# A change to a kernel

A Trainium2 kernel in Tile. Each change is traced through the code before it is run; then its result is given, and at the end why.

## The inputs

The reference program's inputs, by name, type and shape:

~~~text
L0_attn_hidden_states: float32 [2, 1024, 512]
L0_attn_Wq: float32 [512, 1024]
L0_attn_Wk: float32 [512, 1024]
L0_attn_Wv: float32 [512, 2048]
L0_attn_Wg: float32 [512, 2048]
L0_attn_Ws: float32 [512, 1024]
L0_attn_Wo: float32 [2048, 512]
L0_attn_g_norm_weight: float32 [128]
L0_ffn_w_router: float32 [2, 512]
L0_ffn_w_fc: float32 [2, 2048, 512]
L0_ffn_w_proj: float32 [2, 512, 2048]
~~~

## The kernel

This version passes the check below. Parts that the changes do not touch are left out, as marked.

~~~python
from contextlib import ExitStack
import concourse.bass as bass
import concourse.tile as tile
from concourse.ap import dram_disjoint_views
from concourse import mybir
from concourse.bass import ts
from concourse.masks import make_identity
from concourse._compat import with_exitstack
F32 = mybir.dt.float32
AF = mybir.ActivationFunctionType
ALU = mybir.AluOpType
AX = mybir.AxisListType
P = 128
B, T, D = 2, 1024, 512
NT = B * T // P
NBLK = B * T // 512
DC = D // P
# ... lines 18 to 20 left out
H, DK, DV, M = 16, 64, 128, 64
HG = 4
NG = H // HG
NPR = HG // 2
NC = T // P
# ... lines 26 to 28 left out
ROW = D + 4
NOTOK = 1 << 20
# ... lines 31 to 51 left out
):
    nc = tc.nc
    PSUM = bass.MemoryType.PSUM
    const = ctx.enter_context(tc.tile_pool(name="const", bufs=1))
    large = ctx.enter_context(tc.tile_pool(name="large", bufs=11))
    sums = ctx.enter_context(tc.tile_pool(name="sums", bufs=6))
    wpool = ctx.enter_context(tc.tile_pool(name="wq", bufs=1))
    work = ctx.enter_context(tc.tile_pool(name="work", bufs=2))
    small = ctx.enter_context(tc.tile_pool(name="small", bufs=3))
    ps2 = ctx.enter_context(tc.tile_pool(name="ps2", bufs=2, space=PSUM))
    ps1 = ctx.enter_context(tc.tile_pool(name="ps1", bufs=1, space=PSUM))
    def token_rows(ph):
        return [large_tile([P, 4, ROW], f"x{ph}_{blk}") for blk in range(NBLK)]
    def large_tile(shape, name):
        return large.tile(shape, F32, tag="big", name=name)
    def sum_tile(shape, name):
        return sums.tile(shape, F32, tag="sum", name=name)
    rows = token_rows(0)
    wrow = wpool.tile([P, P, DC, NE], F32, tag="wq", name="wrow")
# ... lines 71 to 83 left out
    causal = const.tile([P, NPR, P], F32, tag="causal", name="causal")
# ... lines 85 to 94 left out
    eps = const.tile([P, 1], F32, tag="eps", name="eps")
    nc.gpsimd.memset(eps, EPS)
    warm = const.tile([P, 1], F32, tag="warm", name="warm")
    nc.scalar.activation(warm, eps, AF.Sqrt)
    strict = const.tile([P, P], F32, tag="strict", name="strict")
    nc.gpsimd.tensor_tensor(strict, causal[:, 0, :], ident, ALU.subtract)
    wd = const.tile([P, DC, P], F32, tag="wd", name="wd")
    nc.vector.tensor_tensor(
        wd, wrow[:, :, :, 0].rearrange("p q c -> p c q"),
        wrow[:, :, :, 1].rearrange("p q c -> p c q"), ALU.subtract,
    )
    wd = wd.rearrange("p c q -> p (c q)")
    toki = const.tile([P, NT], mybir.dt.int32, tag="toki", name="toki")
    nc.gpsimd.iota(toki, pattern=[[P, NT]], base=0, channel_multiplier=1)
    tokid = const.tile([P, NT], F32, tag="tokid", name="tokid")
    nc.gpsimd.tensor_copy(tokid, toki)
    tili = const.tile([P, NT], mybir.dt.int32, tag="tili", name="tili")
    nc.gpsimd.iota(tili, pattern=[[P, NT]], base=0, channel_multiplier=0)
    tile0 = const.tile([P, NT], F32, tag="tile0", name="tile0")
    nc.gpsimd.tensor_copy(tile0, tili)
    def number_tokens(rows, blk, to):
        nc.gpsimd.tensor_copy(
            rows[blk][:, :, ROW - 1 : ROW].bitcast(mybir.dt.int32),
            toki[:, ts(to, 4)].unsqueeze(2),
# ... lines 119 to 127 stand in the diff
    nc.vector.tensor_scalar(gnh, gn, 0.5, None, ALU.mult)
    sk_st = const.tile([P, NPR, 2 * M], F32, tag="sk", name="sk")
    sv_st = const.tile([P, NPR, 2 * DV], F32, tag="sv", name="sv")
    nc.gpsimd.memset(sk_st, 0.0)
    nc.gpsimd.memset(sv_st, 0.0)
    sloti = work.tile([P, 2 * P], mybir.dt.int32, tag="e", name="sloti")
    nc.gpsimd.iota(sloti, pattern=[[1, 2 * P]], base=0, channel_multiplier=0)
    slot = work.tile([P, 2 * P], F32, tag="uT", name="slot")
    nc.gpsimd.tensor_copy(slot, sloti)
    xs = tc.dram_tile([NE * REGION, ROW], F32, name="xs")
    xs_views = dram_disjoint_views(xs, NT + NE)
# ... lines 139 to 144 stand in the diff
        return t
    def layernorm_T(src, xT, b, ph):
        for blk in range(2 * b, 2 * b + 2):
            xT[blk] = large_tile([P, DC, 512], f"xnT{ph}_{blk}")
            for j in range(4):
                nm = f"{ph}_{blk}_{j}"
                x = work.tile([P, D], F32, tag="xr", name=f"xr{nm}")
                nc.sync.dma_start(out=x, in_=src[ts(x1_block(blk) * 4 + j, P), :])
                st = small.tile([P, 6], F32, tag="bnst", name=f"bnst{nm}")
                nc.vector.bn_stats(st, x)
                mv = small.tile([P, 2], F32, tag="mv", name=f"mv{nm}")
# ... lines 156 to 159 left out
                nc.vector.tensor_scalar(x, x, mv[:, 0:1], rstd, ALU.subtract, ALU.mult)
                tp = ps1.tile([P, DC, P], F32, tag="tr", name=f"ln{nm}")
                for dc in range(DC):
                    nc.tensor.transpose(tp[:, dc, :], x[:, ts(dc, P)], ident)
                nc.scalar.copy(xT[blk][:, :, ts(j, P)], tp)
                yield
    A_TAGS = ("kET", "v", "sg", "msk")
    OP_TAGS = ((ps2, "at"), (ps2, "at"), (ps1, "ok"), (ps1, "ov"))
    def small_t(shape, tag, name, dt=F32, bufs=2):
        return small.tile(shape, dt, tag=tag, name=name, bufs=bufs)
    def load_expert(src, e, ck, name):
        t = large_tile([P, src.shape[2]], name)
        nc.sync.dma_start(
            out=t, in_=src[bass.ds(e * NHQ + ck, 1), :, :].rearrange("o p f -> p (o f)")
        )
        return t
    class Mixture:
        def __init__(self, ph, plan, split):
            self.ph, self.rows, self.split = ph, None, split
# ... lines 179 to 206 left out
        def rank(self, n):
# ... lines 208 to 223 left out
            V.tensor_tensor(r0, tokid[:, g], rp[:, 0:n], ALU.subtract)
            V.scalar_tensor_tensor(r1, rp[:, 0:n], float(REGION), r0, ALU.add, ALU.subtract)
            V.tensor_tensor(r1, r1, e1[:, g], ALU.mult)
            V.tensor_tensor(self.pos[:, g], r0, r1, ALU.add)
            rstd = rows[:, :, D + 1 : D + 2]
# ... lines 229 to 238 left out
        def count(self, name, *ns):
            total = ps1.tile([P, len(ns)], F32, tag="tr", name=f"{name}p{self.ph}")
            for i, n in enumerate(ns):
# ... lines 242 to 246 left out
        def lead_pass(self):
            V, ph, own = nc.vector, self.ph, self.own
            half = self.passes[0] * P
            total = self.count("nl", self.ranked)
            tab = small_t([P, 2], "ltab", f"ltab{ph}", mybir.dt.int32)
            self.base = small_t([P, 1], "base", f"base{ph}")
            V.tensor_scalar(tab[:, 0:1], total, float(half), None, ALU.is_ge)
            V.tensor_scalar(self.base, total, float(half), float(REGION), ALU.is_ge, ALU.mult)
            V.tensor_copy(tab[:, 1:2], self.base)
            V.tensor_scalar(own[:, 0:1], total, float(half), None, ALU.is_lt)
            ld = nc.sync.value_load
            self.ex = [ld(tab[0:1, 0:1], min_val=0, max_val=1)]
            self.first = [ld(tab[0:1, 1:2], min_val=0, max_val=REGION)]
            self.wfc0 = load_expert(w_fc, self.ex[0], 0, f"wfc{ph}_0_0")
            self.wp0 = load_expert(w_proj, self.ex[0], 0, f"wp{ph}_0_0")
            self.raw0 = self.load_tokens(0)
        def pick(self):
            V, n, s = nc.vector, self.ranked, self.passes[0] * P
            rel = small_t([P, n], "rel", "rel")
            V.scalar_tensor_tensor(rel, self.r0, self.base, self.r1, ALU.subtract, ALU.add)
            one = work.tile([P, n, s], F32, tag="qT", name="one")
            for i in range(n):
                last = V.tensor_scalar(one[:, i, :], slot, rel[:, i : i + 1], None, ALU.is_equal)
            xT = large_tile([P, DC, s], "xsT_0")
            for half in range(2):
                pp = ps2.tile([P, 2, s], F32, tag="at", name=f"pick{half}")
                for dc in range(2):
                    for i in range(n):
                        nc.tensor.matmul(
                            pp[:, dc, :], lhsT=self.xn[i][:, ts(2 * half + dc, P)],
                            rhs=one[:, i, :], start=(i == 0), stop=(i == n - 1),
                        )
                nc.scalar.copy(xT[:, 2 * half : 2 * half + 2, :], pp)
            return xT, last
        def normalize(self):
            self.xn = []
            for i in range(self.ranked):
                row = self.rows[0][:, i, :]
                xn = work.tile([P, D], F32, tag=("og", "th")[i // 2], name=f"xn0_{i}")
                nc.vector.tensor_scalar(
                    xn, row[:, 0:D], row[:, D : D + 1], row[:, D + 1 : D + 2],
                    ALU.subtract, ALU.mult,
                )
                self.xn.append(xn)
        def load_tokens(self, ps):
            n = self.passes[ps]
            raw = large_tile([P, n, ROW], f"xs{self.ph}_{ps}")
            nc.sync.dma_start(
                out=raw,
                in_=xs[bass.ds(self.first[ps], n * P), :].rearrange("(j p) f -> p j f", p=P),
            )
            return raw
        def rest(self):
# ... lines 300 to 309 left out
            V.tensor_reduce(k, lt, AX.X, ALU.add)
            fixed = [0]
            if self.split:
                j = NPASS - 1
                fixed.append(j)
                V.tensor_tensor(own[:, j : j + 1], n1, n0, ALU.subtract)
# ... lines 316 to 318 left out
            for j in fixed:
                V.scalar_tensor_tensor(
                    k, own[:, j : j + 1], -float(self.passes[j]), k, ALU.mult, ALU.add
                )
            free = sorted(set(range(NPASS)) - set(fixed), key=lambda j: (-self.passes[j], j))
            for j in free:
                cap = float(self.passes[j])
                V.tensor_scalar(own[:, j : j + 1], k, cap, None, ALU.is_ge)
                if j != free[-1]:
                    V.scalar_tensor_tensor(k, own[:, j : j + 1], -cap, k, ALU.mult, ALU.add)
# ... lines 329 to 331 left out
            V.tensor_scalar(f0, own[:, 0:1], float(self.passes[0] * P), None, ALU.mult)
            for j in range(1, NPASS):
                start = float(self.starts[j] * P + REGION)
                V.tensor_scalar(f1, f0, -1.0, start, ALU.mult, ALU.add)
                V.scalar_tensor_tensor(f[:, j : j + 1], f0, 2.0, own[:, j : j + 1], ALU.mult, ALU.mult)
                V.scalar_tensor_tensor(
                    f[:, j : j + 1], own[:, j : j + 1], -start, f[:, j : j + 1], ALU.mult, ALU.add
                )
                V.tensor_tensor(f[:, j : j + 1], f[:, j : j + 1], f1, ALU.add)
                if j < NPASS - 1:
                    V.scalar_tensor_tensor(
                        f0, own[:, j : j + 1], float(self.passes[j] * P), f0, ALU.mult, ALU.add
# ... lines 344 to 349 stand in the diff
                for t in range(1 + e):
                    nc.sync.dma_start(
                        out=xs_views[NT + e][bass.ds(end + t * P, P), :], in_=blank
                    )
            for j in range(1, NPASS):
                self.first.append(ld(
                    tab[0:1, 2 + NPASS + j : 3 + NPASS + j],
                    min_val=0, max_val=NE * REGION - self.passes[j] * P,
                ))
                self.ex.append(ld(tab[0:1, 2 + j : 3 + j], min_val=0, max_val=1))
    def ffn(m, views):
        ph, PASSES = m.ph, m.passes
        first, ex, weight, ready = m.first, m.ex, {}, {}
        def weigh_tokens(ps, raw):
# ... lines 364 to 366 left out
            nc.vector.tensor_tensor(
                d.unsqueeze(2), raw[:, :, D + 1 : D + 2], raw[:, :, D + 2 : D + 3], ALU.mult
            )
            nc.vector.scalar_tensor_tensor(mw, d, -1.0, d, ALU.mult, ALU.min)
            nc.scalar.activation(mw, mw, AF.Exp)
            nc.vector.tensor_scalar(mw, mw, 2.0, 2.0, ALU.mult, ALU.add)
            nc.vector.reciprocal(mw, mw)
            weight[ps] = mw
        def prepare(ps, raw):
            n = PASSES[ps]
            xT = ready[ps] = large_tile([P, DC, n * P], f"xsT{ph}_{ps}")
            for j in range(n):
                xn = work.tile([P, D], F32, tag="og", name=f"xn{ph}_{ps}_{j}")
                nc.vector.tensor_scalar(
                    xn, raw[:, j, 0:D], raw[:, j, D : D + 1], raw[:, j, D + 1 : D + 2],
                    ALU.subtract, ALU.mult,
                )
                tp = ps1.tile([P, DC, P], F32, tag="tr", name=f"lt{ph}_{ps}_{j}")
# ... lines 385 to 390 left out
        def activate(h, hc, nm, psum=False):
# ... lines 392 to 394 left out
                r = work.tile([P, n], F32, tag="th", name=f"r{nm}")
# ... lines 396 to 406 left out
                hp = ps2.tile([P, n], F32, tag="pj", name=f"hp{nm}")
# ... lines 408 to 416 left out
        def token_sums(ps, xT):
            lo, hi = slice(0, 256), slice(256, 512)
            T = sum_tile([P, 3, 2, 256], f"T{ph}_{ps}")
            b12 = xT[:, 0:2, hi]
            V = nc.vector
            V.tensor_tensor(T[:, 0], b12, xT[:, 0:2, lo], ALU.subtract)
            yield
            V.tensor_tensor(T[:, 1], xT[:, 2:4, hi], T[:, 0], ALU.subtract)
            yield
            V.tensor_tensor(b12, xT[:, 2:4, hi], b12, ALU.subtract)
            yield
            V.tensor_tensor(T[:, 2], xT[:, 2:4, lo], T[:, 1], ALU.subtract)
            ready[ps, "T"] = T[:, 0], T[:, 1], b12, T[:, 2]
        def weight_sums(ps, ck, wfc):
            w = wfc.rearrange("p (k d h) -> p k d h", k=2, d=2)
            lo, hi = slice(0, 256), slice(256, 512)
            S = sum_tile([P, 3, 2, 256], f"S{ph}_{ps}_{ck}")
            a21 = w[:, 0, :, hi]
            G = nc.gpsimd
            G.tensor_tensor(S[:, 0], a21, w[:, 1, :, hi], ALU.add)
            G.tensor_tensor(S[:, 1], S[:, 0], w[:, 0, :, lo], ALU.subtract)
            G.tensor_tensor(a21, w[:, 0, :, lo], a21, ALU.subtract)
            G.tensor_tensor(S[:, 2], w[:, 1, :, lo], S[:, 1], ALU.subtract)
            return S[:, 0], S[:, 1], a21, S[:, 2]
        def output_sums(ps, ck, wp):
            w = wp.rearrange("p (k q d) -> p k q d", k=2, q=2)
            lo, hi = slice(0, 256), slice(256, 512)
            R = sum_tile([P, 3, 2, 256], f"R{ph}_{ps}_{ck}")
            b12 = w[:, 0, :, hi]
            G = nc.gpsimd
# ... lines 447 to 451 left out
        def unit_sums(ps, ck, q, a):
            nm = f"Q{ph}_{ps}_{ck}_{q}"
            if ck % 2 == 0:
                S = work.tile([P, 4, 256], F32, tag="qT", name=nm)
                S = [S[:, i, :] for i in range(4)]
            else:
                S = []
# ... lines 459 to 468 left out
        def hidden_fast(ps, ck, xT, T, wfc, S, a, sums):
# ... lines 470 to 472 left out
            for q in range(2):
                nm = f"{ph}_{ps}_{ck}_{q}"
                first, second = ts(q, P), slice(256 + q * P, 256 + (q + 1) * P)
                U = ps2.tile([P, 256], F32, tag="pj", name=f"hU{nm}")
                V = ps2.tile([P, 256], F32, tag="pj", name=f"hV{nm}")
                C = ps1.tile([P, 256], F32, tag="st", name=f"hC{nm}")
                def product(bank, left, right, start):
                    for d in range(2):
                        m.mark = nc.tensor.matmul(
                            bank, lhsT=left[:, d, :], rhs=right[:, d, :],
                            start=start and d == 0, stop=d == 1, skip_group_check=True,
                        )
                def keep(name):
                    t = work.tile([P, 256], F32, tag=name, name=f"{name}{nm}")
                    nc.scalar.copy(t, U)
                    return t
                hA = work.tile([P, 512], F32, tag="oT", name=f"hA{nm}")
                hB = work.tile([P, 512], F32, tag="oT", name=f"hB{nm}")
                product(U, w[:, 0, :, first], xT[:, 0:2, lo], True)
                p1 = keep("rC")
# ... lines 493 to 497 left out
                u2 = keep("e")
                yield
                product(U, S[2][:, :, first], T[2], False)
                u3 = keep("uT")
# ... lines 502 to 511 left out
        def send(ps, j, raw):
            tok = raw[:, j, ROW - 1 : ROW].bitcast(mybir.dt.int32)
            to, most = views[m.starts[ps] + j], NT * P - 1
            if m.split and ps == NPASS - 1:
                to, most = to[0:T, :], T - 1
# ... lines 517 to 524 left out
        def project_fast(ps, ck, a, S, wp, R, p, raw):
# ... lines 526 to 533 left out
            def product(bank, left, right, first, last):
                for t in range(2):
                    for q in range(2):
                        nc.tensor.matmul(
                            bank[:, t, :], lhsT=left(q)[:, ts(t, P)], rhs=right(q),
                            start=first and q == 0 and (t == 0 or last),
                            stop=last and q == 1, skip_group_check=True,
                        )
                        yield
            def keep(i, left, right):
                yield from product(p[i], left, right, ck == 0, ck == NHQ - 1)
            def add(i, left, right):
                bank = ps2.tile([P, 2, 256], F32, tag="at", name=f"oa{i}_{nm}")
# ... lines 547 to 558 left out
        def finish_fast(ps, p, raw):
            V, acc = nc.vector, p["sum"]
            u3 = work.tile([P, 2, 256], F32, tag="th", name=f"ou3{ph}_{ps}")
# ... lines 562 to 568 left out
            yield
            V.tensor_tensor(acc[:, 3], u3, acc[:, 3], ALU.add)
            for j in range(4):
                yield
                y = raw[:, j, 0:D].rearrange("p (c d) -> p c d", c=2)
                i = 2 * (j // 2)
                V.scalar_tensor_tensor(
                    y, acc[:, i : i + 2, j % 2, :], weight[ps][:, j : j + 1], y,
                    ALU.mult, ALU.add,
                )
                send(ps, j, raw)
        def project(ps, ck, a, wp, ops, raw):
            for j in range(PASSES[ps]):
                if ck == 0:
                    pool, tag = OP_TAGS[j]
                    ops.append(pool.tile([P, D], F32, tag=tag, name=f"op{ph}_{ps}_{j}"))
                for hc in range(HQ // P):
                    nc.tensor.matmul(
                        ops[j], lhsT=a[hc][:, ts(j, P)], rhs=wp[:, ts(hc, D)],
                        start=(ck == 0 and hc == 0), stop=(ck == NHQ - 1 and hc == HQ // P - 1),
                    )
                    yield
                if ck == NHQ - 1:
                    y = raw[:, j, 0:D]
                    nc.vector.scalar_tensor_tensor(
                        y, ops[j], weight[ps][:, j : j + 1], y, ALU.mult, ALU.add
                    )
                    send(ps, j, raw)
        def run(steps, n):
            for _ in range(n if steps else 0):
                next(steps, None)
        pending = ending = None
        for ps in range(NPASS):
            fast = PASSES[ps] == 4
            ops = {} if fast else []
            for ck in range(NHQ):
                if ps == 0 and ck == 0:
                    wfc, wp, raw = m.wfc0, m.wp0, m.raw0
                    if m.split:
                        m.normalize()
                        ready[0], last = m.pick()
                    else:
                        for _ in prepare(0, raw):
                            pass
                else:
                    wfc = load_expert(w_fc, ex[ps], ck, f"wfc{ph}_{ps}_{ck}")
                    wp = load_expert(w_proj, ex[ps], ck, f"wp{ph}_{ps}_{ck}")
                if ck == (0 if ps else 2) and ps + 1 < NPASS:
                    raw_next = m.load_tokens(ps + 1)
                a, products, prep = [], [], None
                if fast:
                    S, R = weight_sums(ps, ck, wfc), output_sums(ps, ck, wp)
                    steps = hidden_fast(ps, ck, ready[ps], ready[ps, "T"], wfc, S, a, products)
                else:
                    steps = hidden(ps, ck, ready[ps], wfc, a)
                if ck == NHQ - 1 and ps + 1 < NPASS:
                    weigh_tokens(ps + 1, raw_next)
                    prep = prepare(ps + 1, raw_next)
                yield ps, ck
                early = ps == 0 and m.split
                for i, _ in enumerate(steps):
# ... lines 630 to 632 left out
                    if early and ck == 1:
                        with tc.issue_after(m.mark.ins), tc.issue_after(m.mark_dve.ins):
                            for _ in range((1, 2, 0, 0)[i]):
                                m.rank_next()
                    yield ps, ck
                if ps == 0 and ck == 0 and m.split:
                    with tc.issue_after(last.ins), tc.issue_after(m.mark.ins):
                        for _ in range(m.groups[1]):
                            m.feed()
                    with tc.issue_after(m.mark.ins), tc.issue_after(m.mark_dve.ins):
                        while m.seen < NT:
                            m.measure()
                if ps == 0 and ck == 1:
                    with tc.issue_after(m.mark.ins), tc.issue_after(m.mark_dve.ins):
                        weigh_tokens(0, raw)
                        m.rest()
                with tc.issue_after(m.mark.ins):
                    for _ in prep or ():
                        pass
                for _ in pending or ():
                    pass
                for _ in ending or ():
                    pass
                ending = None
                if ck == 0 and ps and PASSES[ps - 1] == 4:
                    ending = finish_fast(ps - 1, *before)
                    next(ending)
                if fast:
                    pending = project_fast(ps, ck, a, products, wp, R, ops, raw)
                else:
                    pending = project(ps, ck, a, wp, ops, raw)
            before = ops, raw
            if ps + 1 < NPASS:
                raw = raw_next
        for _ in pending:
            pass
        if fast:
            for _ in finish_fast(ps, ops, raw):
                pass
    class Unit:
        pass
# ... lines 674 to 680 stand in the diff
            self.rows[blk] = large_tile([P, 4, ROW], f"x{self.ph}_{blk}")
            for j in range(4):
                nc.sync.dma_start(
# ... lines 684 to 787 stand in the diff
                u.qT = prev.qT
                return
            u.qT = work.tile([P, NPR, 512], F32, tag="qT", name=f"qT{u.nm}")
            for pr in range(NPR):
                pj = ps2.tile([P, 512], F32, tag="pj", name=f"pq{u.nm}_{pr}")
# ... lines 793 to 799 stand in the diff
        def transpose_keys_slots(u):
            tp = ps1.tile([P, 2 * NPR, P], F32, tag="tr", name=f"tk{u.nm}")
            for pr in range(NPR):
                nc.tensor.transpose(tp[:, pr, :], u.k[:, ts(pr, P)], ident)
                nc.tensor.transpose(tp[:, NPR + pr, :], u.E[:, ts(pr, P)], ident)
            u.kET = work.tile([P, 2 * NPR, P], F32, tag="kET", name=f"kET{u.nm}", bufs=3)
            nc.scalar.copy(u.kET, tp)
        def masked_products(u, name, lT, rT):
            m = work.tile([P, HG, P], F32, tag="msk", name=f"{name}{u.nm}", bufs=3)
            for j in range(2):
                r = slice(j * 64, (j + 1) * 64)
                pp = ps2.tile([P, NPR, P], F32, tag="at", name=f"{name}p{u.nm}_{j}")
# ... lines 812 to 816 left out
                nc.vector.tensor_tensor(m[:, ts(j, NPR), :], pp, causal[:, 0:NPR, :], ALU.mult)
            return m
        def scores(u):
            u.A = masked_products(
                u, "A", u.kET[:, 0:NPR, :], u.qT[:, :, ts(u.c % 4, P)]
            )
        def running_sum(u, prev):
            u.CT = work.tile([P, NPR, P], F32, tag="CT", name=f"CT{u.nm}")
            for pr in range(NPR):
                nc.vector.tensor_tensor_scan(
                    u.CT[:, pr, :], ones, u.kET[:, NPR + pr, :],
                    prev.CT[:, pr, P - 1 : P] if u.c else 0.0, ALU.mult, ALU.add,
                )
            u.rC = work.tile([P, NPR, P], F32, tag="rC", name=f"rC{u.nm}")
            nc.vector.reciprocal(u.rC, u.CT)
        def slot_scores(u):
            op = ps2.tile([P, NPR, P], F32, tag="at", name=f"ok{u.nm}")
# ... lines 834 to 878 left out
            tp = ps1.tile([P, NPR, P], F32, tag="tr", name=f"tu{u.nm}")
# ... lines 880 to 887 left out
        def outputs(u):
# ... lines 889 to 905 left out
            nc.vector.tensor_tensor(ms, ms, u.rs, ALU.mult)
            nc.vector.tensor_tensor(ms, ms, u.rs, ALU.mult)
            nc.scalar.activation(ms, ms, AF.Sqrt, bias=eps, scale=1.0 / DV)
            nc.vector.reciprocal(ms, ms)
            nc.vector.tensor_tensor(ms, ms, u.rs, ALU.mult)
            sg = u.sg.rearrange("p (h v) -> p h v", h=HG)
            u.gated = nc.gpsimd.tensor_tensor(sg, sg, ms.to_broadcast([P, HG, DV]), ALU.mult)
            u.og = work.tile([P, HG, DV], F32, tag="og", name=f"og{u.nm}")
            nc.vector.tensor_tensor(u.og, op, sg, ALU.mult)
        def update_value_state(u):
            if u.c == NC - 1:
                return
            sp = ps1.tile([P, NPR, DV], F32, tag="st", name=f"svp{u.nm}")
            for h in range(HG):
                j = h % 2
                nc.tensor.matmul(
                    sp[j * M : (j + 1) * M, h // 2, :],
                    lhsT=u.E[:, ts(h, M)], rhs=u.v[:, ts(h, DV)], start=True, stop=True,
                )
            for j in range(2):
                r, v = slice(j * M, (j + 1) * M), ts(j, DV)
# ... lines 927 to 929 left out
                else:
                    nc.vector.tensor_tensor(st, sp[r, :, :], st, ALU.add)
        def transpose_out(u):
            tp = ps1.tile([P, HG, P], F32, tag="tr", name=f"to{u.nm}")
            for h in range(HG):
                nc.tensor.transpose(tp[:, h, :], u.og[:, h, :], ident)
            u.oT = work.tile([P, HG, P], F32, tag="oT", name=f"oT{u.nm}")
            nc.scalar.activation(u.oT, tp, AF.Copy, scale=gnh)
        def project_out(u):
            tag = "at" if u.i >= NT - 2 and u.g == NG - 1 else "pj"
# ... lines 940 to 946 stand in the diff
            nc.vector.tensor_tensor(x, pj, x, ALU.add)
            if u.g == NG - 1:
                then.feed()
        units = []
        for b in range(B):
            for g in range(NG):
                for c in range(NC):
                    u = Unit()
                    u.g, u.b, u.c = g, b, c
                    u.i = b * NC + c
                    u.blk = u.i // 4
                    u.nm = f"_{g}_{u.i}"
                    u.n = len(units)
# ... lines 960 to 975 stand in the diff
            old = units[i - 2] if i >= 2 else None
            def step():
                if not cur:
                    next(then_steps)
# ... lines 980 to 987 stand in the diff
            if old:
# ... lines 989 to 994 stand in the diff
            if old:
                project_out(old)
            step()
            if mid:
                update_key_state(mid)
                slot_weights(mid)
            if cur:
# ... lines 1002 to 1021 stand in the diff
                running_sum(cur, mid)
                queries(cur, mid)
                scores(cur)
                if cur.g == NG - 1 and cur.b == 0:
# ... lines 1026 to 1031 stand in the diff
                    elif cur.c == 3:
                        next(then_steps)
    first_mixture = Mixture(0, FIRST, True)
    last_mixture = Mixture(2, LAST, False)
    att = Attention(1)
    first_mixture.rows = rows
    for i in range(FIRST[1][0]):
# ... lines 1039 to 1051 stand in the diff
    attention(att, last_mixture, last_steps)
    for _ in last_steps:
        pass
def kernel(**inputs):
    import numpy as np
    import concourse.bacc as bacc
    from concourse.bass_utils import run_bass_kernel_spmd
    a = {k.removeprefix("L0_"): np.asarray(v) for k, v in inputs.items()}
    def columns(w, per):
        return w.reshape(DC, P, -1, per).transpose(2, 1, 0, 3)
    fc = a["ffn_w_fc"].reshape(NE, NHQ, HQ, DC, P).transpose(0, 1, 4, 3, 2)
    proj = a["ffn_w_proj"].reshape(NE, D, NHQ, HQ // P, P).transpose(0, 2, 4, 3, 1)
    ks = np.concatenate(
        [columns(a["attn_Wk"], HG * DK), columns(a["attn_Ws"], HG * M)], axis=3
    )
    laid = {
        "x": a["attn_hidden_states"].reshape(NT, P, D),
        "w_fc": fc.reshape(NE * NHQ, P, DC * HQ),
        "w_proj": proj.reshape(NE * NHQ, P, HQ // P * D),
        "w_router": a["ffn_w_router"].reshape(NE, DC, P).transpose(2, 1, 0).reshape(P, DC * NE),
        "w_q": columns(a["attn_Wq"], HG * DK).reshape(NG, P, -1),
        "w_ks": ks.reshape(NG, P, -1),
        "w_v": columns(a["attn_Wv"], HG * DV).reshape(NG, P, -1),
        "w_g": columns(a["attn_Wg"], HG * DV).reshape(NG, P, -1),
        "w_o": a["attn_Wo"].reshape(NG, HG, DV, D).transpose(0, 2, 1, 3).reshape(NG, P, -1),
# ... lines 1077 to 1080 left out
    for name, v in laid.items():
        v = np.ascontiguousarray(v)
        arrays[f"in_{name}_dram"] = v
        args.append(
            nc.dram_tensor(f"in_{name}_dram", v.shape, mybir.dt.from_np(v.dtype), kind="ExternalInput").ap()
        )
    args.append(nc.dram_tensor("out_0_dram", (NT, P, D), F32, kind="ExternalOutput").ap())
# ... lines 1088 to 1091 left out
~~~

## The check

Each version is built for the chip and then run in the instruction-level simulator with its race detector on. The run must end, and the outputs must be finite and agree with the reference within bounds. A version can fail by a data race, a semaphore race, a deadlock, NaN or inf, wrong values, a read of memory that it has not written, or a refusal by the build. The simulator fills memory that was never written with NaN and refuses most reads of bytes that still belong to an earlier tile. Tile gives a tile its slot at its first write; tiles of one tag take their slots in the order in which the code first writes them, while other ready work may be reordered; a deadlock over slots is found when the kernel is built.

## Change 1, to the kernel above

~~~diff
--- before.py
+++ after.py
@@ -119,9 +119,6 @@
         )
     for blk in range(NBLK):
         number_tokens(rows, blk, x1_block(blk))
-    blank = const.tile([P, ROW], F32, tag="blank", name="blank")
-    nc.gpsimd.memset(blank[:, 0 : ROW - 1], 0.0)
-    nc.gpsimd.memset(blank[:, ROW - 1 : ROW].bitcast(mybir.dt.int32), NOTOK)
     gn = const.tile([P, 1], F32, tag="gn", name="gn")
     nc.sync.dma_start(out=gn, in_=g_norm)
     gnh = const.tile([P, 1], F32, tag="gnh", name="gnh")
@@ -139,6 +136,8 @@
     x1 = tc.dram_tile([NT * P, D], F32, name="x1")
     x1_views = dram_disjoint_views(x1, NSLOT // P)
     out_views = dram_disjoint_views(out.rearrange("n p d -> (n p) d"), NSLOT // P)
+    vg_sums = [tc.dram_tile([P, 2 * 4 * 512], F32, name=f"vgs{g}") for g in range(NG)]
+    ks_sums = [tc.dram_tile([P, 2 * 4 * 256], F32, name=f"kss{g}") for g in range(NG)]
     def load_w(src, name):
         t = large_tile([P, src.shape[1]], name)
         nc.sync.dma_start(out=t, in_=src)
@@ -344,6 +343,9 @@
                     )
             V.tensor_scalar(tab[:, 2 : 2 + NPASS], own, -1.0, 1.0, ALU.mult, ALU.add)
             V.tensor_copy(tab[:, 3 + NPASS :], f[:, 1:])
+            blank = sum_tile([P, ROW], f"blank{ph}")
+            nc.gpsimd.memset(blank[:, 0 : ROW - 1], 0.0)
+            nc.gpsimd.memset(blank[:, ROW - 1 : ROW].bitcast(mybir.dt.int32), NOTOK)
             ld = nc.sync.value_load
             for e in range(NE):
                 end = ld(tab[0:1, e : e + 1], min_val=e * REGION, max_val=e * REGION + NT * P)
@@ -674,7 +676,7 @@
     class Attention:
         def __init__(self, ph):
             self.ph, self.rows, self.xT = ph, [None] * NBLK, [None] * NBLK
-            self.weights, self.vg, self.sums = {}, {}, {}
+            self.vg, self.ks, self.q, self.o = {}, {}, {}, {}
         def norm(self, b):
             return layernorm_T(x1, self.xT, b, self.ph)
         def load_rows(self, blk):
@@ -684,104 +686,169 @@
                     out=self.rows[blk][:, j, 0:D], in_=x1[ts(x1_block(blk) * 4 + j, P), :]
                 )
             number_tokens(self.rows, blk, blk)
-        def group_weights(self, b, g):
-            if (b, g) not in self.weights:
-                wq = wpool.tile([P, DC * HG * DK], F32, tag="wq", name=f"wq{b}_{g}")
-                wks = load_w(w_ks[g], f"wks{b}_{g}")
-                nc.sync.dma_start(out=wq, in_=w_q[g])
-                wv, wg = self.value_gate_weights(b, g)
-                self.weights[b, g] = wks, wq, wv, wg, load_w(w_o[g], f"wo{b}_{g}")
-            return self.weights[b, g]
-        def value_gate_weights(self, b, g):
-            if (b, g) not in self.vg:
-                self.vg[b, g] = load_w(w_v[g], f"wv{b}_{g}"), load_w(w_g[g], f"wg{b}_{g}")
-            return self.vg[b, g]
-        def group_sums(self, b, g):
-            wv, wg = (
-                w.rearrange("p (k d n) -> p k d n", k=2, d=2) for w in self.value_gate_weights(b, g)
-            )
-            T = [sum_tile([P, 3, 512], f"G{b}_{g}_{d}") for d in range(2)]
-            self.sums[b, g] = wv, wg, T
+        def weight_sums(self):
             G = nc.gpsimd
-            for d in range(2):
-                b12 = wg[:, 0, d]
-                G.tensor_tensor(T[d][:, 0], b12, wv[:, 0, d], ALU.subtract)
+            def sums(b11, b12, b21, b22, T):
+                G.tensor_tensor(T[:, 0], b12, b11, ALU.subtract)
                 yield
-                G.tensor_tensor(T[d][:, 1], wg[:, 1, d], T[d][:, 0], ALU.subtract)
+                G.tensor_tensor(T[:, 1], b22, T[:, 0], ALU.subtract)
                 yield
-                G.tensor_tensor(b12, wg[:, 1, d], b12, ALU.subtract)
+                G.tensor_tensor(b12, b22, b12, ALU.subtract)
                 yield
-                G.tensor_tensor(T[d][:, 2], wv[:, 1, d], T[d][:, 1], ALU.subtract)
+                G.tensor_tensor(T[:, 2], b21, T[:, 1], ALU.subtract)
                 yield
+            def store(to, T, t3):
+                nc.sync.dma_start(out=to[:, 0:2], in_=T[:, 0:2])
+                nc.sync.dma_start(out=to[:, 2], in_=t3)
+                nc.sync.dma_start(out=to[:, 3], in_=T[:, 2])
+            done = None
+            for g in range(NG):
+                for d in range(2):
+                    w = large_tile([P, 4, 512], f"gw{g}_{d}")
+                    for i, src in enumerate((w_v, w_g)):
+                        nc.sync.dma_start(
+                            out=w[:, 2 * i : 2 * i + 2, :],
+                            in_=src[g].rearrange("p (k d n) -> p k d n", k=2, d=2)[:, :, d, :],
+                        )
+                    if done:
+                        store(*done)
+                    T = sum_tile([P, 3, 512], f"G{g}_{d}")
+                    yield from sums(w[:, 0], w[:, 2], w[:, 1], w[:, 3], T)
+                    to = vg_sums[g].rearrange("p (t d n) -> p t d n", t=4, d=2)[:, :, d, :]
+                    done = to, T, w[:, 2]
+            for g in range(NG):
+                w = load_w(w_ks[g], f"kw{g}").rearrange("p (k d n c) -> p k d n c", k=2, d=2, n=2)
+                store(*done)
+                T = sum_tile([P, 3, 2, 256], f"K{g}")
+                yield from sums(w[:, 0, :, 0], w[:, 0, :, 1], w[:, 1, :, 0], w[:, 1, :, 1], T)
+                done = ks_sums[g].rearrange("p (t d c) -> p t d c", t=4, d=2), T, w[:, 0, :, 1]
+            store(*done)
+        def load_values_gates(self, b, g):
+            nm = f"{b}_{g}"
+            sums = vg_sums[g].rearrange("p (h t d n) -> p h t d n", h=2, t=2, d=2)
+            T = []
+            wv = load_w(w_v[g], f"wv{nm}").rearrange("p (k d n) -> p k d n", k=2, d=2)
+            for h in range(2):
+                T.append(large_tile([P, 2, 2, 512], f"vgT{h}_{nm}"))
+                nc.sync.dma_start(out=T[h], in_=sums[:, h])
+                if h == 0:
+                    b22 = sum_tile([P, 2, 512], f"wg{nm}")
+                    nc.sync.dma_start(
+                        out=b22, in_=w_g[g].rearrange("p (k d n) -> p k d n", k=2, d=2)[:, 1]
+                    )
+            self.vg[b, g] = wv[:, 0], wv[:, 1], b22, T[0][:, 0], T[0][:, 1], T[1][:, 0], T[1][:, 1]
+        def load_keys_slots(self, b, g):
+            nm = f"{b}_{g}"
+            w = w_ks[g].rearrange("p (k d n c) -> p k d n c", k=2, d=2, n=2)
+            B = sum_tile([P, 3, 2, 256], f"wks{nm}")
+            for k in range(2):
+                nc.sync.dma_start(out=B[:, k], in_=w[:, k, :, 0])
+            T = large_tile([P, 4, 2, 256], f"ksT{nm}")
+            nc.sync.dma_start(out=T, in_=ks_sums[g].rearrange("p (t d c) -> p t d c", t=4, d=2))
+            nc.sync.dma_start(out=B[:, 2], in_=w[:, 1, :, 1])
+            self.ks[b, g] = B[:, 0], B[:, 1], B[:, 2], T[:, 0], T[:, 1], T[:, 2], T[:, 3]
+        def load_queries(self, b, g):
+            self.q[b, g] = wpool.tile([P, DC * HG * DK], F32, tag="wq", name=f"wq{b}_{g}")
+            nc.sync.dma_start(out=self.q[b, g], in_=w_q[g])
+        def load_outputs(self, b, g):
+            self.o[b, g] = load_w(w_o[g], f"wo{b}_{g}")
     def attention(att, then, then_steps):
         rows, xT = att.rows, att.xT
         then.rows = rows
-        def project_tokens(u, w, name):
-            pj = ps2.tile([P, 512], F32, tag="pj", name=f"{name}{u.nm}")
-            for dc in range(DC):
+        def product(bank, left, right, start):
+            for d in range(2):
                 nc.tensor.matmul(
-                    pj, lhsT=xT[u.blk][:, dc, ts(u.c % 4, P)], rhs=w[:, ts(dc, 512)],
-                    start=(dc == 0), stop=(dc == DC - 1),
-                )
-            return pj
-        def keys_slots(u):
-            pj = project_tokens(u, u.wks, "pks")
-            u.k = work.tile([P, HG * DK], F32, tag="k", name=f"k{u.nm}")
-            nc.scalar.copy(u.k, pj[:, 0 : HG * DK])
-            u.E = work.tile([P, HG * M], F32, tag="E", name=f"E{u.nm}", bufs=3)
-            nc.vector.tensor_scalar(u.E, pj[:, HG * DK :], -32.0, 32.0, ALU.max, ALU.min)
-            nc.scalar.activation(u.E, u.E, AF.Exp)
+                    bank, lhsT=left[:, d], rhs=right[:, d],
+                    start=start and d == 0, stop=d == 1, skip_group_check=True,
+                )
+        def halves(u):
+            x = xT[u.blk]
+            t0, t1 = (ts(v.c % 4, P) for v in (u, units[u.n + 1]))
+            return x[:, 0:2, t0], x[:, 2:4, t0], x[:, 0:2, t1], x[:, 2:4, t1]
+        def token_sums(u):
+            a11, a12, a21, a22 = halves(u)
+            u.S = S = sum_tile([P, 4, 2, P], f"X{u.nm}")
+            V = nc.vector
+            V.tensor_tensor(S[:, 0], a21, a22, ALU.add)
+            V.tensor_tensor(S[:, 1], S[:, 0], a11, ALU.subtract)
+            V.tensor_tensor(S[:, 2], a11, a21, ALU.subtract)
+            V.tensor_tensor(S[:, 3], a12, S[:, 1], ALU.subtract)
         def values_gates(u):
             pair = u, units[u.n + 1]
-            wv, wg, T = att.sums[u.b, u.g]
-            x = xT[u.blk]
-            t0, t1 = (ts(v.c % 4, P) for v in pair)
-            S = sum_tile([P, 4, 2, P], f"X{u.nm}")
+            B11, B21, B22, T1, T2, T3, T4 = att.vg[u.b, u.g]
+            a11, a12, a21, a22 = halves(u)
             U = ps1.tile([P, 512], F32, tag="ok", name=f"U{u.nm}")
-            def product(bank, left, right, start):
-                for d in range(2):
-                    nc.tensor.matmul(
-                        bank, lhsT=left[:, d, :], rhs=right(d),
-                        start=start and d == 0, stop=d == 1, skip_group_check=True,
-                    )
-            def keep(tag, name):
+            def keep(bank, tag, name):
                 t = work.tile([P, 512], F32, tag=tag, name=f"{name}{u.nm}")
-                nc.scalar.copy(t, U)
+                nc.scalar.copy(t, bank)
                 return t
             def out(tag, v):
                 return work.tile([P, 512], F32, tag=tag, name=f"{tag}{v.nm}", bufs=3)
-            V = nc.vector
-            product(U, x[:, 0:2, t0], lambda d: wv[:, 0, d], True)
-            p1 = keep("th", "p1")
-            V.tensor_tensor(S[:, 0], x[:, 0:2, t1], x[:, 2:4, t1], ALU.add)
-            V.tensor_tensor(S[:, 1], S[:, 0], x[:, 0:2, t0], ALU.subtract)
-            V.tensor_tensor(S[:, 2], x[:, 0:2, t0], x[:, 0:2, t1], ALU.subtract)
-            V.tensor_tensor(S[:, 3], x[:, 2:4, t0], S[:, 1], ALU.subtract)
+            def gate(v, bank, other):
+                v.sg = out("sg", v)
+                nc.vector.tensor_tensor(v.sg, bank, other, ALU.add)
+                th = work.tile([P, HG * DV], F32, tag="th", name=f"th{v.nm}")
+                nc.scalar.activation(th, v.sg, AF.Tanh, scale=0.5)
+                nc.vector.scalar_tensor_tensor(v.sg, th, 1.0, v.sg, ALU.add, ALU.mult)
+            product(U, a11, B11, True)
+            p1 = keep(U, "th", "p1")
+            token_sums(u)
             C = ps2.tile([P, 512], F32, tag="pj", name=f"C{u.nm}")
-            product(C, x[:, 2:4, t0], lambda d: wv[:, 1, d], True)
-            pair[0].v = out("v", pair[0])
-            V.tensor_tensor(pair[0].v, C, p1, ALU.add)
-            yield
-            product(U, S[:, 1], lambda d: T[d][:, 1], False)
-            u2 = keep("xr", "u2")
-            yield
-            product(U, S[:, 2], lambda d: wg[:, 0, d], False)
-            u3 = keep("th", "u3")
-            C = ps2.tile([P, 512], F32, tag="pj", name=f"V{u.nm}")
-            product(C, S[:, 0], lambda d: T[d][:, 0], True)
-            pair[1].sg = out("sg", pair[1])
-            V.tensor_tensor(pair[1].sg, C, u3, ALU.add)
-            yield
-            product(U, x[:, 2:4, t1], lambda d: T[d][:, 2], False)
+            product(C, a12, B21, True)
+            u.v = out("v", u)
+            nc.vector.tensor_tensor(u.v, C, p1, ALU.add)
+            yield
+            V = ps2.tile([P, 512], F32, tag="pj", name=f"V{u.nm}")
+            product(V, u.S[:, 0], T1, True)
+            p5 = keep(V, "th", "p5")
+            product(U, u.S[:, 1], T2, False)
+            u2 = keep(U, "xr", "u2")
+            yield
+            product(V, u.S[:, 3], B22, False)
+            gate(u, V, u2)
+            yield
+            product(U, u.S[:, 2], T3, False)
+            gate(pair[1], U, p5)
+            yield
+            product(U, a22, T4, False)
             pair[1].v = out("v", pair[1])
             nc.scalar.copy(pair[1].v, U)
-            product(C, S[:, 3], lambda d: wg[:, 1, d], False)
-            pair[0].sg = out("sg", pair[0])
-            V.tensor_tensor(pair[0].sg, C, u2, ALU.add)
-            for v in pair:
-                th = work.tile([P, HG * DV], F32, tag="th", name=f"th{v.nm}")
-                nc.scalar.activation(th, v.sg, AF.Tanh, scale=0.5)
-                V.scalar_tensor_tensor(v.sg, th, 1.0, v.sg, ALU.add, ALU.mult)
+            yield
+        def keys_slots(u):
+            pair = u, units[u.n + 1]
+            B11, B21, B22, T1, T2, T3, T4 = att.ks[u.b, u.g]
+            a11, a12, a21, a22 = halves(u)
+            bank = ps2.tile([P, 2, 256], F32, tag="pj", name=f"kU{u.nm}")
+            U, V = bank[:, 0], bank[:, 1]
+            def keep(bank, tag):
+                t = work.tile([P, 256], F32, tag=tag, name=f"{tag}{u.nm}", bufs=1)
+                nc.scalar.copy(t, bank)
+                return t
+            def key(v):
+                v.k = work.tile([P, HG * DK], F32, tag="k", name=f"k{v.nm}")
+                return v.k
+            def slot(v, bank, other):
+                v.E = work.tile([P, HG * M], F32, tag="E", name=f"E{v.nm}", bufs=3)
+                nc.vector.tensor_tensor(v.E, bank, other, ALU.add)
+                nc.vector.tensor_scalar(v.E, v.E, -32.0, 32.0, ALU.max, ALU.min)
+                nc.scalar.activation(v.E, v.E, AF.Exp)
+            product(U, a11, B11, True)
+            p1 = keep(U, "kp")
+            C = ps2.tile([P, 256], F32, tag="pj", name=f"kC{u.nm}")
+            product(C, a12, B21, True)
+            nc.vector.tensor_tensor(key(u), C, p1, ALU.add)
+            product(V, u.S[:, 0], T1, False)
+            p5 = keep(V, "kv")
+            product(U, u.S[:, 1], T2, False)
+            u2 = keep(U, "ku")
+            product(V, u.S[:, 3], B22, False)
+            slot(u, V, u2)
+            yield
+            product(U, u.S[:, 2], T3, False)
+            slot(pair[1], U, p5)
+            yield
+            product(U, a22, T4, False)
+            nc.scalar.copy(key(pair[1]), U)
             yield
         def queries(u, prev):
             if u.c % 4:
@@ -793,7 +860,7 @@
                 for dc in range(DC):
                     c0 = dc * HG * DK + pr * P
                     nc.tensor.matmul(
-                        pj, lhsT=u.wq[:, c0 : c0 + P], rhs=xT[u.blk][:, dc, :],
+                        pj, lhsT=att.q[u.b, u.g][:, c0 : c0 + P], rhs=xT[u.blk][:, dc, :],
                         start=(dc == 0), stop=(dc == DC - 1),
                     )
                 nc.scalar.mul(u.qT[:, pr, :], pj, DK ** -0.5)
@@ -940,7 +1007,7 @@
             pj = ps2.tile([P, D], F32, tag=tag, name=f"po{u.nm}")
             for h in range(HG):
                 nc.tensor.matmul(
-                    pj, lhsT=u.oT[:, h, :], rhs=u.wo[:, ts(h, D)],
+                    pj, lhsT=u.oT[:, h, :], rhs=att.o[u.b, u.g][:, ts(h, D)],
                     start=(h == 0), stop=(h == HG - 1),
                 )
             x = rows[u.blk][:, u.c % 4, 0:D]
@@ -960,16 +1027,15 @@
                     units.append(u)
         n = len(units)
         norm = att.norm(1)
-        ahead = group = None
+        ahead = keys = None
         def project_ahead(i):
             nonlocal ahead
             if ahead is None and i % 2 and i + 1 < n:
-                u = units[i + 1]
-                ahead = values_gates(u)
+                ahead = values_gates(units[i + 1])
             if ahead is not None:
                 next(ahead)
-        project_ahead(-1)
-        project_ahead(-1)
+        for _ in range(3):
+            project_ahead(-1)
         for i in range(n + 2):
             cur = units[i] if i < n else None
             mid = units[i - 1] if 1 <= i <= n else None
@@ -980,8 +1046,11 @@
             if mid:
                 slot_scores(mid)
             if cur:
-                cur.wks, cur.wq, _, _, cur.wo = att.group_weights(cur.b, cur.g)
-                keys_slots(cur)
+                if i % 2:
+                    project_ahead(i)
+                else:
+                    keys = keys_slots(cur)
+                    next(keys)
             step()
             if mid:
                 slot_softmax(mid)
@@ -989,6 +1058,8 @@
                 transpose_out(old)
             if cur:
                 project_ahead(i)
+                if i % 2 == 0:
+                    next(keys)
             step()
             if mid:
                 transpose_u(mid)
@@ -1002,20 +1073,11 @@
                 project_ahead(i)
                 if i % 2 == 0:
                     ahead = None
+                    next(keys)
             step()
             if mid:
                 outputs(mid)
                 update_value_state(mid)
-                if mid.c == 1:
-                    group = None
-                    if mid.n + NC < n:
-                        v = units[mid.n + NC]
-                        att.value_gate_weights(v.b, v.g)
-                        group = att.group_sums(v.b, v.g)
-                if 2 <= mid.c < 6 and group:
-                    with tc.issue_after(mid.gated.ins):
-                        next(group)
-                        next(group)
             step()
             if cur:
                 transpose_keys_slots(cur)
@@ -1026,6 +1088,16 @@
                     next(norm)
                 if cur.g == 0 and cur.c in (1, 2):
                     att.load_rows(2 * cur.b + cur.c - 1)
+                if cur.c >= 4 and cur.n + NC < n:
+                    v = units[cur.n + NC]
+                    if cur.c == 4:
+                        att.load_queries(v.b, v.g)
+                    elif cur.c == 5:
+                        att.load_values_gates(v.b, v.g)
+                    elif cur.c == 6:
+                        att.load_keys_slots(v.b, v.g)
+                    else:
+                        att.load_outputs(v.b, v.g)
                 if cur.g == NG - 1 and cur.b == B - 1:
                     if cur.c == 1:
                         then.lead_pass()
@@ -1039,13 +1111,17 @@
         first_mixture.feed()
     first_mixture.lead_pass()
     norm = att.norm(0)
+    weight_steps = att.weight_sums()
     for ps, ck in ffn(first_mixture, x1_views):
         if ps == NPASS - 1 and ck == 3:
             with tc.issue_after(first_mixture.mark_dve.ins):
                 next(norm, None)
-            if (0, 0) not in att.sums:
-                for _ in att.group_sums(0, 0):
-                    pass
+            if (0, 0) not in att.vg:
+                for load in (att.load_values_gates, att.load_keys_slots, att.load_queries, att.load_outputs):
+                    load(0, 0)
+        many = 1 if ps == 0 and ck == 3 else (0, 0, 2, 0, 1, 0)[ps] if ck < 3 else 0
+        for _ in range(many):
+            next(weight_steps, None)
     for _ in norm:
         pass
     last_steps = ffn(last_mixture, out_views)
~~~

### Trace

1. Hunks in order.
- `blank`: leaves `const`, becomes a `sum` tile in `rest()`.
- `vg_sums`, `ks_sums`: new DRAM tiles.
- `Attention.__init__`: new dictionaries `ks`, `q`, `o`; `vg` stays.
- `weight_sums`: makes the combinations once, using tags `big` and `sum`, and stores them.
- `load_*`: per group, `big` holds `wv`, `vgT0`, `vgT1`, `ksT`, `wo`; `sum` holds `wg`, `wks`; `wq` stays in its own pool.
- `values_gates`: five segments, U in `ok`, C and V in `pj`.
- `keys_slots`: three segments, one shared `pj` bank plus C, new work tags `kp`, `kv`, `ku`.
- `queries`, `project_out`: weights come from `att.q`, `att.o`.
- Loop: three starts before it, new generator calls, `group_sums` gone, next-group loads at c = 4 to 7.
- Driver: `weight_steps` runs inside the first mixture.

2. Algebra. With T1=B12-B11, T2=B22-T1, T3=B22-B12, T4=B21-T2, bank U collects P1, P6, P7, A22·T4. Bank V collects P5 then P3. `gate(u, V, u2)` gives P5+P3+P1+P6, which is C12. `gate(pair[1], U, p5)` gives P1+P6+P7+P5, which is C22. The last U is C21, and `C`+`p1` is C11. The stored order (T1, T2 from `T[:, 0:2]`, then `t3`, then `T[:, 2]`) matches the load. Values are right.

3. Does the shared bank in `keys_slots` lose a sum? `product(U, a11, B11, True)` clears the bits of the 2 KiB bank, as the Trainium skill's PSUM page describes. V's first product has start False on columns 256 to 511, finds clear bits and overwrites. Later products to either half accumulate, and no second start occurs. That closes it.

4. Generator counts. Before the loop: three calls, segments 1 to 3. At i=0 there are two, segments 4 and 5, then `ahead = None`. At i=1 the three calls start pair 2. At i=n-1, an odd number, `i + 1 < n` is false and nothing runs. `keys` is advanced three times per even i, for three yields. `u.S` is written in segment 1, before its reader in `keys_slots`. No StopIteration appears.

5. `pj` has 2 slots. V lives from segment 2 to 3, both on odd i. `kU` lives across an even i, where segments 4 and 5 allocate no `pj`; `po` takes the other slot. `p5` in `th` lives across to the even i beside one gate `th`; two slots suffice. These do not fail alone.

6. SBUF: `kp`, `kv`, `ku` add 3072 bytes and `blank` gives back 2080 with its padding. The growth is about 1 KiB, and the full total has omitted terms.

7. `big` has 11 slots. Middle transition, b=0, g=3. At c=4 the live tiles are rows 0 and 1, xT1, xT2, xT3 and five weights, 10 in all, since xT0 ended with pair 2. At c=5 the new `wv` and `vgT0` can replace the old ones, whose last reads are pair 6's segments 1 and 2 in this same trip; `vgT1` makes 11. At c=6 the old `vgT1` and `ksT` are finished. At c=7 the new `wo` makes 11. It fits.

8. Last group, b=1, g=3, c=1. Live: rows 2 and 3, xT2 and xT3, `wv`, `vgT0`, `vgT1`, `ksT`, `wo`, or 9. `then.lead_pass()` adds `wfc0`, `wp0`, `raw0`, which is 12. Does `raw0` hang? xT2's last readers are pair 2 at local c=2, and they need neither `raw0` nor any DMA behind it. xT2 goes and `raw0` gets its slot.

9. Same group, c=3. `elif cur.c == 3: next(then_steps)` enters `ffn`. Since `Mixture(2, LAST, False)` is not split, `for _ in prepare(0, raw)` runs at once and creates `xT = ready[ps] = large_tile(...)`. Live then: rows 2 and 3 (2), xT3 (1), the five weights (5), `wfc0`, `wp0`, `raw0` (3). That is 11, and `xsT2_0` is the twelfth. Before the change the weights in `big` were `wks`, `wv`, `wg`, `wo`, so the count was 10+1=11, exactly the pool.

10. Who can release one of the 11? Rows 2 and 3 wait for `project_out` up to c=7. xT3 serves units 4 to 7. `raw0`, `wfc0`, `wp0` are read by `ffn` after `xsT2_0`. `wo` waits for unit 7. `ksT` is last read by keys of pair 6, `vgT0` in segment 2 and `vgT1` in segment 5 of pair 6. The earliest is `wv`, last read by `product(C, a12, B21, True)` in segment 1 of pair 6, at local i=5.

11. Can that product happen while `xsT2_0` waits? `prepare` transposes into `tp`, tag `tr`, one slot in `ps1`. The lines that drain `tp` are left out, but `tp` is the transposed token tile whose only use in `prepare` is to fill `xT`, so the drain is a write of `xsT2_0` and waits for the slot. `tr` stays held.

12. At i=4, `transpose_out(old)` for unit 2 takes a `tr` tile, first written after `lt2_0_0` in code order, so it cannot begin. `oT` of unit 2 is then missing and `project_out(old)` cannot write `po` of unit 2, tag `pj`. At i=5 the `C` of pair 6 is a later `pj` tile and must follow `po` of unit 2. So `product(C, ...)` is blocked and `wv` is not released. The ring closes: `xsT2_0` → `wv` → `C6` → `po2` → `oT2` → `tr` → drain into `xsT2_0`. Reordering other ready work cannot cut it, because each link is a data need, a wait for a slot of a full tag, or the write order of a tag.

13. Could an earlier `tr` escape exist? Unit 2's `transpose_out` is issued only at i=4, after the i=3 tail that holds `next(then_steps)`. That removes the escape.

14. Remaining places. `blank` in `rest()` is filled by both memsets before its DMA reads. The `big` tiles of `weight_sums` are transient; the first mixture's exact pass sizes are left out. Each DRAM store is emitted by a later step of the same generator, and the readers are tracked by Tile.

15. Weighing: sums, banks and generator counts hold. The fifth `big` weight tile makes the demand at b=1, g=3, c=3 twelve against eleven, with a cycle through `tr` and `pj`. It is independent of timing, so the forecast is a slot deadlock found when the kernel is built.

Verdict before the run: it deadlocks (chance of passing: 12 in 100).

### Result

The version deadlocked.

~~~text
DeadlockException: Deadlock detected!
Tile xsT2_0_12100 (needed by I-12108, InstTensorCopy from kernel.py::389) is waiting for a slot of tag 'big' of pool 'large' (bufs=11); all of that tag's slots are held by ksT1_3_11378, vgT0_1_3_11225, vgT1_1_3_11229, wfc2_0_0_11810, wo1_3_11511, wp2_0_0_11812, wv1_3_11223, x1_2_8400, x1_3_8550, xnT1_3_7565, xs2_0_11814.
Tile xn2_0_2_12117 (needed by I-12118, InstTensorScalarPtr from kernel.py::382) is waiting for a slot of tag 'og' of pool 'work' (bufs=2); all of that tag's slots are held by og_3_10_12070, xn2_0_1_12109.
Tile lt2_0_1_12111 (needed by I-12112, InstMatmult from kernel.py::388) is waiting for a slot of tag 'tr' of pool 'ps1' (bufs=1); all of that tag's slots are held by lt2_0_0_12103.
If the tiles on a line above must be live at the same time, raise bufs= for their tag or give some of them another tag.
  line 1164, in kernel: with tile.TileContext(nc) as tc:
~~~

## Trying a fix

Steps 9 to 12 found this. The message's eleven holders of `big` are step 9's tiles, with `xs2_0` as `raw0`; `xsT2_0` is the twelfth, and `lt2_0_0` holds `tr`, which is step 12's ring. Its `xn2_0_2` line only queues behind that. The start of `ffn` must follow the last read of `wv`.

~~~diff
--- before.py
+++ after.py
@@ -1102,5 +1102,5 @@
                     if cur.c == 1:
                         then.lead_pass()
-                    elif cur.c == 3:
+                    elif cur.c == 5:
                         next(then_steps)
     first_mixture = Mixture(0, FIRST, True)
~~~

At local c = 5 the three segments of pair 6 that read `wv` and `vgT0` are already written, so `xsT2_0` waits only for earlier work, and ten `big` tiles remain live. The number of calls of `next(then_steps)` stays the same and no space is added. If the first pass is fast, its sums meet `wks` and `X`, at most six `sum` tiles. Left-out lines and a later hidden fault are the remaining risk. Chance of passing: 77 in 100.

The patched version passed the check.

The run confirms the cure in the check; the patched version was not run on a chip. Its cost is that `prepare` is written two trips later. "three segments of pair 6 that read `wv` and `vgT0`" is wrong: segments 1 and 2 read them, the third reads `wg`. "must follow the last read of `wv`" is too strong: one `big` tile fewer would also do. Row block 2 ends in trip 5 unless left-out `feed` lines read it later, so "ten" may be nine.

## Why change 1 failed

The stated rule decides it: a tile takes its slot at its first write, and tiles of one tag are first written in code order. Reordering therefore could not bring the last read of `wv` forward. Before the change the four `big` weights left exactly one slot for the tile that `prepare` fills, the one that xT2 gives back by trip 3, so its copy waited for no later work while it held `tr`.

On a chip. The build stops while the instructions are being ordered, so no program exists and nothing reaches a chip.

The trace in hindsight. The forecast was right, and steps 9 to 12 decided it. Step 7 miscounts: "At c=7 the new `wo` makes 11". xT1 and the old `vgT1` and `ksT` end in trip 6, so at most 10 remain. Step 10 says "Rows 2 and 3 wait for `project_out` up to c=7"; block 2 holds only c=0 to 3, whose last `project_out` is in trip 5, still after the `wv` read. Step 11 rested on left-out drain lines; the printed `InstTensorCopy` needing `xsT2_0` confirms it. Step 14 left open whether the stores of `weight_sums` are all made. The patched version leaves those hunks alone and passed with finite outputs that agree with the reference, which bears out the stores, the sums and the banks together, none of them tested alone.

To carry over. When a change adds a long-lived tile to a full tag, recount that tag at every point where a prefetch overlaps it. Then check whether the tile left without a slot is one that can wait, or one whose writer meanwhile holds a slot of any other tag that is needed to free the others.
